# A change to a kernel

A Trainium2 kernel in Tile. Each change is traced through the code before it is run; then its result is given, and at the end why.

## The inputs

From the reference program:

~~~python
kernel_name = 'mk_cond_resid_d2_seqx_r2_6e4bb0'
_drawn_inputs = setup_inputs
def setup_inputs(seed: int=0):
    np.random.seed(seed)
    _w = jnp.asarray
    def _rec_inputs():
        import jax
        import jax.numpy as jnp
        _rk = jax.random.key(seed)
        x = -1.528e-05 + 0.9999 * jax.random.normal(jax.random.fold_in(_rk, 1), (128, 128, 512), jnp.float32)
        _lenS = 128 - jax.random.randint(jax.random.fold_in(_rk, 7), (128,), 0, max(1, 128 // 4) + 1, jnp.int32)
        _lenS2 = 128 - jax.random.randint(jax.random.fold_in(_rk, 8), (128,), 0, max(1, 128 // 4) + 1, jnp.int32)
        cond_1024 = -0.00608245 + 1.00131 * jax.random.normal(jax.random.fold_in(_rk, 11), (128, 512), jnp.float32)
        return (x, cond_1024)
    x, cond_1024 = _rec_inputs()
    def _L0_cond_setup():
        import jax, jax.numpy as jnp
        import numpy as np
        LATENT = 512
        key = jax.random.key(seed)
        k1, k2, k3, k4 = jax.random.split(key, 4)
        B, T, D = (64, 256, LATENT)
        h_t = jax.random.normal(k1, (B, D), dtype=jnp.float32)
        z = jax.random.normal(k2, (B, T, D), dtype=jnp.float32)
        bound = 1.0 / np.sqrt(2 * D)
        W = jax.random.uniform(k3, (D, 2 * D), minval=-bound, maxval=bound, dtype=jnp.float32)
        b = jax.random.uniform(k4, (D,), minval=-bound, maxval=bound, dtype=jnp.float32)
        alpha = jnp.full((D,), 0.1, dtype=jnp.float32)
        return {'h_t': h_t, 'z': z, 'W': W, 'b': b, 'alpha': alpha}
    _L0_cond_all = _L0_cond_setup()
    _L0_cond_in = {k: v for k, v in _L0_cond_all.items() if k in ('W', 'b', 'alpha')}
    del _L0_cond_all
    def _L1_cond_setup():
        import jax, jax.numpy as jnp
        import numpy as np
        N, T, D, H = (64, 256, 512, 512)
        key = jax.random.key(seed)
        k1, k2, k3, k4 = jax.random.split(key, 4)
        x = jax.random.normal(k1, (N, T, D), dtype=jnp.float32)
        h0 = jax.random.normal(k2, (N, H), dtype=jnp.float32)
        Wx = jax.random.normal(k3, (D, H), dtype=jnp.float32) / jnp.sqrt(jnp.float32(D))
        Wh = jax.random.normal(k4, (H, H), dtype=jnp.float32) / jnp.sqrt(jnp.float32(H))
        b = jnp.zeros((H,), dtype=jnp.float32)
        return {'x': x, 'h0': h0, 'Wx': Wx, 'Wh': Wh, 'b': b}
    _L1_cond_all = _L1_cond_setup()
    _L1_cond_in = {k: v for k, v in _L1_cond_all.items() if k in ('Wx', 'Wh', 'b')}
    del _L1_cond_all
    return {'x': x, 'cond_1024': cond_1024, 'L0_cond_W': _L0_cond_in['W'], 'L0_cond_b': _L0_cond_in['b'], 'L0_cond_alpha': _L0_cond_in['alpha'], 'L1_cond_Wx': _L1_cond_in['Wx'], 'L1_cond_Wh': _L1_cond_in['Wh'], 'L1_cond_b': _L1_cond_in['b']}
def setup_inputs(seed=0):
    import zlib
    import numpy as np
    out = dict(_drawn_inputs(seed))
    spreads = {'L0_cond_alpha': (0.10000000149011612, 0.6), 'L1_cond_b': (0.0, 0.1)}
    factors = {'L0_cond_b': 26.719}
    for name, (base, spread) in spreads.items():
        noise = np.random.default_rng([zlib.crc32(name.encode()), seed]).standard_normal(out[name].shape)
        drawn = base * np.exp(spread * noise) if base else spread * noise
        out[name] = jnp.asarray(drawn.astype(out[name].dtype))
    for name, factor in factors.items():
        out[name] = (out[name] * factor).astype(out[name].dtype)
    return out
~~~

## The kernel

This version passes the check below. Lines that stand in the diff are not repeated here, as marked.

~~~python
from contextlib import ExitStack
import concourse.bass as bass
import concourse.tile as tile
from concourse import mybir
from concourse._compat import with_exitstack
F32 = mybir.dt.float32
AF = mybir.ActivationFunctionType
ALU = mybir.AluOpType
@with_exitstack
def kernel_body(
    ctx: ExitStack,
    tc: tile.TileContext,
    x: bass.AP,
    cond: bass.AP,
    w0: bass.AP,
    b0: bass.AP,
    alpha: bass.AP,
    wx1: bass.AP,
    wh1: bass.AP,
    b1: bass.AP,
    out: bass.AP,
):
    nc = tc.nc
    N, T, D = x.shape
    P = 128
    C = D // P
    Q = 4
    S = 32
    G = 4
    H = G // 2
    NG = T // G
    AHEAD = 2 * G
    LAG = 2 * G + 1
    assert N == P and D == Q * C * S and T % G == 0
    const = ctx.enter_context(tc.tile_pool(name="const", bufs=1))
    xpool = ctx.enter_context(tc.tile_pool(name="xpool", bufs=5))
    opool = ctx.enter_context(tc.tile_pool(name="opool", bufs=3))
    tpool = ctx.enter_context(tc.tile_pool(name="tpool", bufs=5))
# ... lines 39 to 50 stand in the diff
        if t < 2 * G:
            return {
                2: [(0, 1, OUTER[6:])], 3: [(0, 2, OUTER[:2])], 4: [(0, 2, OUTER[2:4])],
                5: [(0, 2, OUTER[4:6])], 6: [(0, 2, OUTER[6:]), (1, 0, OUTER[:1])], 7: [(1, 0, OUTER[1:4])],
            }.get(t, [])
        if g == NG - 1:
            said = (
                [(1, g - 2, OUTER[4:])], [(1, g - 1, OUTER[:2])],
                [(1, g - 1, OUTER[2:4])], [(1, g - 1, OUTER[4:])],
            )[k]
        elif t >= T:
            said = [(1, NG - 1, (OUTER[0:1], OUTER[1:2], OUTER[2:3], OUTER[3:5], OUTER[5:])[t - T])] if t < T + 5 else []
        else:
            said = (
                [(1, g - 2, OUTER[4:])], [(0, g + 1, OUTER[:4])],
                [(0, g + 1, OUTER[4:])], [(1, g - 1, OUTER[:4])],
            )[k]
        return [x for x in said if 0 <= x[1] < NG]
    start, clock = [], 26.0
    for t in range(T + LAG + 4):
        start.append(clock)
# ... lines 72 to 78 stand in the diff
    o_view = out.rearrange("(a i) t (q r) -> t q i a r", i=S, q=Q)
    both = (nc.sync, nc.scalar)
    def load_x(t, engines=(nc.sync,)):
        x_in[t] = xpool.tile([P, C, P], F32, tag="x", name=f"x_{t}")
        for q in range(Q):
            engines[q % len(engines)].dma_start(out=x_in[t][q * S : (q + 1) * S], in_=x_view[t, q])
    def store(t, o):
        for q in range(Q):
            engine = both[q % 2] if t == T - 1 else nc.sync
            engine.dma_start(out=o_view[t, q], in_=o[q * S : (q + 1) * S])
    w_in = {}
    def load_w0(h, name):
        view = w0.rearrange("(a i) (h q r) -> h q i a r", i=S, h=2, q=Q)[h]
        tile_ = tpool.tile([P, C, G, P], F32, tag="T", name=f"{name}_in")
        w_in[name] = tile_.rearrange("p a m r -> p (a m) r")
        for q in range(Q):
            both[q % 2].dma_start(out=w_in[name][q * S : (q + 1) * S], in_=view[q])
    def load_w1(w, name):
        view = w.rearrange("(q c j) n -> q j c n", q=Q, c=C)
        tile_ = tpool.tile([P, C, G, P], F32, tag="T", name=f"{name}_in")
        w_in[name] = tile_.rearrange("p c m r -> p c (m r)")
        for q in range(Q):
            nc.sync.dma_start(out=w_in[name][q * S : (q + 1) * S], in_=view[q])
    rows = const.tile([S, 3, S], F32, tag="rows", name="rows")
# ... lines 103 to 109 stand in the diff
        for i, v in enumerate((b0, alpha, b1)):
            nc.gpsimd.dma_start(
                out=rows[: Q * C, i], in_=v.rearrange("(a j) -> a j", j=S)
            )
        cond_view = cond.rearrange("(a i) (q r) -> q i a r", i=S, q=Q)
        for q in range(Q):
            nc.gpsimd.dma_start(out=cond_in[q * S : (q + 1) * S], in_=cond_view[q])
    def small_vectors():
        nc.vector.transpose(turned, rows)
        for q in range(Q):
            nc.vector.tensor_copy(
                per_feature[q * S : (q + 1) * S], turned[:, :, q * C : (q + 1) * C]
            )
        nc.vector.tensor_scalar(leak, per_feature[:, 1], -1.0, 1.0, ALU.mult, ALU.add)
    def from_natural(dst, src):
        nc.vector.transpose(
            dst.rearrange("p c (a i) -> p c a i", i=S), src.rearrange("p a (c j) -> p c a j", j=S)
        )
    def to_natural(dst, src):
        nc.vector.transpose(
            dst.rearrange("p a (c j) -> p c a j", j=S), src.rearrange("p c (a i) -> p c a i", i=S)
        )
    def transpose_w0(w_T, name, kc):
        nc.vector.transpose(
            w_T[:, kc].rearrange("p m (q i) -> p m q i", i=S),
            w_in[name].rearrange("p (q m) (c j) -> p c m q j", q=Q, j=S)[:, kc],
        )
    def permute_w1(w_P, name, kc):
        nc.scalar.copy(
            w_P[:, kc].rearrange("p m (q j) -> p m q j", q=Q),
            w_in[name][:, kc].rearrange("p (q m j) -> p m q j", q=Q, m=C),
        )
    PAIRS = {
        "left": {1: (0, 0), 2: (0, 1), 4: (1, 1)}, "right": {1: (0, 0), 2: (1, 0), 3: (1, 1)},
# ... lines 144 to 157 stand in the diff
            6: (lambda: b(1, 1), lambda: out(0)),
            7: (lambda: b(1, 1), lambda: b(0, 1)),
# ... lines 160 to 250 stand in the diff
            for m in range(2):
                for c in range(C):
                    nc.tensor.matmul(
# ... lines 254 to 378 stand in the diff
            order = [(c, m) for c in range(C) for m in range(C)]
            if t > 0:
                order.sort(key=lambda p: (p[1] // 2, p[0], p[1]))
            for c, m in order:
                nc.tensor.matmul(
# ... lines 384 to 392 stand in the diff
        if k == 0:
            ring[g] = tpool.tile([P, C, G, P], F32, tag="T", name=f"T_{g}")
        from_natural(ring[g][:, :, k, :], x_in.pop(t))
    def at_of(t):
        g, k = divmod(t, G)
# ... lines 398 to 404 stand in the diff
            f = 2 * i + m
            nc.scalar.activation(
                gate[:, m], gate[:, m], AF.Sigmoid, bias=per_feature[:, 0, f : f + 1]
            )
    def mix0(t, i):
        gate = L0.state.pop((t, i))
        nc.vector.tensor_tensor(gate, gate, at_of(t)[:, two[i]], ALU.mult)
# ... lines 412 to 433 stand in the diff
        store(t, o)
    at(0.0, load_small)
    at(0.1, load_w0, 1, "wz")
    at(0.2, load_x, 0, both)
    for n, t in enumerate((4, 5, 6, 7)):
        at(0.3 + 0.01 * n, load_x, t, (both[t % 2],))
    at(0.4, load_w0, 0, "wh0")
    at(0.5, load_x, 1)
    at(12.5, small_vectors)
    at(9.5, prepare_x, 0)
    at(9.51, load_x, 2)
    for kc in range(C):
        at(10.0 + 0.6 * kc, transpose_w0, L0.w, "wz", kc)
    at(11.9, L0.input_product, 0)
    for t, time in ((4, 12.6), (5, 13.3), (6, 14.7), (7, 15.4)):
        at(time, prepare_x, t)
# ... lines 450 to 456 stand in the diff
    for kc in range(C):
        at(18.9 + 0.6 * kc, transpose_w0, L0.wh, "wh0", kc)
    at(start[0] + 1.0, prepare_x, 1)
    at(start[0] + 1.01, load_x, 3)
    at(start[0] + 1.02, load_w1, wx1, "wx")
    at(start[0] + 1.03, load_w1, wh1, "wh1")
    at(start[1] + 1.0, prepare_x, 2)
    at(start[2] + 1.0, prepare_x, 3)
    for kc in range(C):
# ... lines 466 to 474 stand in the diff
        if AHEAD <= t + AHEAD < T:
            at((now, start[0] + 2.0, start[0] + 3.0, start[1] + 3.0)[t] if t < G else now + 0.01, load_x, t + AHEAD)
        if t < T:
            for i in range(2):
                end = now + STATE * (1 + i) / 2
                at(now + STATE * i / 2, L0.state_product, t, i, h0)
# ... lines 481 to 489 stand in the diff
            now += STATE
        u = t - LAG
        if u >= 0:
            for i in range(2):
                end = now + STATE * (1 + i) / 2
# ... lines 495 to 538 stand in the diff
_INS = [
    "x", "cond_1024", "L0_cond_W", "L0_cond_b", "L0_cond_alpha",
    "L1_cond_Wx", "L1_cond_Wh", "L1_cond_b",
]
_OUTS = [((128, 128, 512), "float32")]
def kernel(**inputs):
    import numpy as _np
    import concourse.bacc as _bacc
    import concourse.tile as _tile
    from concourse import mybir as _mybir
    from concourse.bass_utils import run_bass_kernel_spmd as _run
    nc = _bacc.Bacc("TRN2", target_bir_lowering=False, num_devices=1)
    arrays, args = {}, []
    for name in _INS:
        a = _np.ascontiguousarray(inputs[name])
        arrays[f"in_{name}_dram"] = a
        args.append(nc.dram_tensor(f"in_{name}_dram", a.shape, _mybir.dt.from_np(a.dtype), kind="ExternalInput").ap())
    for i, (shape, dtype) in enumerate(_OUTS):
        dt = _mybir.dt.from_np(_np.dtype(dtype))
        args.append(nc.dram_tensor(f"out_{i}_dram", shape, dt, kind="ExternalOutput").ap())
    with _tile.TileContext(nc) as tc:
        kernel_body(tc, *args)
    r = _run(nc, [arrays], core_ids=[0])
    got = tuple(r.results[0][f"out_{i}_dram"] for i in range(len(_OUTS)))
    return got[0]
~~~

## The check

Each version is built for the chip and then run in the instruction-level simulator with its race detector on. The run must end, and the outputs must be finite and agree with the reference within bounds. A version can fail by a data race, a semaphore race, a deadlock, NaN or inf, wrong values, a read of memory that it has not written, or a refusal by the build. The simulator fills memory that was never written with NaN and refuses most reads of bytes that still belong to an earlier tile. Tile gives a tile its slot at its first write; tiles of one tag take their slots in the order in which the code first writes them, while other ready work may be reordered; a deadlock over slots is found when the kernel is built. The race detector takes semaphore waits and drains, with what follows from them, as order. Queue order serves between TensorE's matmuls and transposes, except in the row-tile case below; on another engine it does not order a compute instruction's write after an earlier compute instruction's read, whatever the distance. It also counts as data races, when nothing orders them, two engines on one PSUM bank and 32-partition quadrant, reads included; two matmuls from different row tiles of one tiling mode into one bank and quadrant; and two Pool instructions in which different Q7 cores both read or both write the same 16 partitions, the cores being counted from each operand's start partition. A wait on an engine's compute instruction covers its earlier compute instructions. Most reads of SBUF or PSUM bytes last written under another tensor's name are refused, padding included.

## Change 1, to the kernel above

~~~diff
--- before.py
+++ after.py
@@ -39,12 +39,13 @@
     spool = ctx.enter_context(tc.tile_pool(name="spool", bufs=1))
     cpool = ctx.enter_context(tc.tile_pool(name="cpool", bufs=1))
     hpool = ctx.enter_context(tc.tile_pool(name="hpool", bufs=2))
-    work = ctx.enter_context(tc.tile_pool(name="work", bufs=2))
     psum = ctx.enter_context(tc.tile_pool(name="psum", bufs=1, space=bass.MemoryType.PSUM))
     plan = []
     def at(time, fn, *args):
         plan.append((time, len(plan), fn, args))
     STATE, PRODUCT, DEEP = 3.57, 1.73, 1.56
+    def cost(layer, g):
+        return PRODUCT if (layer, g) == ("a", 1) else DEEP
     OUTER = 1, 2, 6, 5, 7, 3, 4
     def shares(t):
         g, k = divmod(t, G)
@@ -72,7 +73,7 @@
         layers = (t < T) + (t >= LAG)
         busy = STATE * layers + (STATE + 0.6 if t < G - 1 else 0.0)
         for layer, g, which in shares(t):
-            busy += (DEEP if layer == 0 and g > 1 else PRODUCT) * len(which)
+            busy += cost("ab"[layer], g) * len(which)
         clock += max(busy, STATE + (3.0 if t < T else 0.7))
     x_in = {}
     x_view = x.rearrange("(a i) t (q r) -> t q i a r", i=S, q=Q)
@@ -103,7 +104,7 @@
     turned = const.tile([S, 3, S], F32, tag="turned", name="turned")
     per_feature = const.tile([P, 3, C], F32, tag="per_feature", name="per_feature")
     leak = const.tile([P, C], F32, tag="leak", name="leak")
-    cond_in = work.tile([P, C, P], F32, tag="s", name="cond_in")
+    cond_in = opool.tile([P, C, P], F32, tag="o", name="cond_in")
     condT = const.tile([P, C, P], F32, tag="condT", name="condT")
     def load_small():
         nc.gpsimd.memset(rows, 0.0)
@@ -144,14 +145,15 @@
     }
     SUM = {5: 0, 6: 1, 7: 2, 3: 3}
     COMBINATION = {5: 0, 6: 1, 7: 2, 4: 3}
+    INNER = 1, 2, 6, 3, 7, 4, 5
     def sums(eng, out, a, which):
         one, two, op = {
             5: (lambda: a(1, 0), lambda: a(1, 1), ALU.add),
-            6: (lambda: out(0), lambda: a(0, 0), ALU.subtract),
+            6: (lambda: out(5), lambda: a(0, 0), ALU.subtract),
             7: (lambda: a(0, 0), lambda: a(1, 0), ALU.subtract),
-            3: (lambda: a(0, 1), lambda: out(1), ALU.subtract),
+            3: (lambda: a(0, 1), lambda: out(6), ALU.subtract),
         }[which]
-        eng.tensor_tensor(out(SUM[which]), one(), two(), op)
+        eng.tensor_tensor(out(which), one(), two(), op)
     def combinations(eng, out, b, which):
         one, two = {
             5: (lambda: b(0, 1), lambda: b(0, 0)),
@@ -160,91 +162,159 @@
             4: (lambda: b(1, 0), lambda: out(1)),
         }[which]
         eng.tensor_tensor(out(COMBINATION[which]), one(), two(), ALU.subtract)
-    banks = {}
-    def bank(tag, name):
-        banks[tag] = psum.tile([P, 4, P], F32, tag=tag, name=f"{tag}_{name}")
+    sets = {}
+    shared = {}
+    def pair_of(which):
+        return "56" if which in (5, 6) else "73"
+    def buffer(key, kind, shape):
+        if (key, kind) not in shared:
+            shared[key, kind] = spool.tile(shape, F32, tag=kind, name=f"{kind}_{key[0]}_{key[1]}")
+        return shared[key, kind]
     class Layer:
-        X, V, V2 = "B0", "B1", "A1"
-        def __init__(self, name):
-            self.name = name
-            self.S, self.kept, self.pre, self.state = {}, {}, {}, {}
+        def __init__(self, name, X, V):
+            self.name, self.X, self.V = name, X, V
+            self.kept, self.parts, self.state = {}, {}, {}
             self.w = const.tile([P, C, C, P], F32, tag=f"w{name}", name=f"w{name}")
             self.wh = const.tile([P, C, C, P], F32, tag=f"wh{name}", name=f"wh{name}")
             self.wc = const.tile([P, 4, 2, 2, P], F32, tag=f"wc{name}", name=f"wc{name}")
+            self.raw = const.tile([P, 3, 4, P], F32, tag=f"wr{name}", name=f"wr{name}")
+            self.nested = const.tile([P, 4, 4, P], F32, tag=f"wn{name}", name=f"wn{name}")
         def block(self, k, n):
             return self.w[:, 2 * k : 2 * k + 2, 2 * n : 2 * n + 2, :]
         def combine_weights(self, which, eng):
             combinations(eng, lambda j: self.wc[:, j], self.block, which)
+        def combine_raw(self, which, eng):
+            w = self.w.rearrange("p (k a) (n b) f -> p a b k n f", a=2, b=2)
+            combinations(eng, lambda j: self.raw[:, 0, j], lambda a, b: w[:, a, b, 0, 0], which)
+            combinations(eng, lambda j: self.raw[:, 1:3, j], lambda a, b: w[:, a, b, 1], which)
+        def combine_nested(self, which, eng):
+            combinations(eng, lambda j: self.nested[:, :, j], lambda a, b: self.wc[:, :, a, b], which)
         def act(self, g, i, k):
             return ring[g][:, 2 * k : 2 * k + 2, H * i : H * i + H, :]
-        def add_up(self, g, which):
-            if which == 5:
-                self.S[g] = spool.tile(
-                    [P, 4, 2, H, P], F32, tag=f"s{self.name}", name=f"s{self.name}_{g}"
+        def sum_of(self, g, which):
+            return buffer((self.name, g), "S" + pair_of(which), [P, 2, 2, H, P])[:, SUM[which] % 2]
+        def add_up(self, g, which, eng):
+            sums(eng, lambda j: self.sum_of(g, j), lambda i, k: self.act(g, i, k), which)
+        def add_up_raw(self, g, row, which, eng):
+            x = ring[g].rearrange("p (k a) (i b) n -> p b a i k n", a=2, b=2)
+            if row == 0:
+                out = buffer((self.name, g), "R12", [P, 2, 4, P])
+                sums(eng, lambda j: out[:, :, SUM[j]], lambda b, a: x[:, b, a, 0], which)
+            else:
+                out = buffer((self.name, g), "R4", [P, 4, P])
+                sums(eng, lambda j: out[:, SUM[j]], lambda b, a: x[:, b, a, 1, 1], which)
+        def add_up_nested(self, g, pair, which, eng):
+            S = shared[(self.name, g), "S" + pair]
+            out = buffer((self.name, g), "N" + pair, [P, 2, 4, P])
+            sums(eng, lambda j: out[:, :, SUM[j]], lambda b, a: S[:, :, a, b], which)
+        def left(self, g, outer, i=None):
+            if outer in SUM:
+                if i is None:
+                    return self.sum_of(g, outer)
+                if i in SUM:
+                    return shared[(self.name, g), "N" + pair_of(outer)][:, SUM[outer] % 2, SUM[i]]
+                b, a = PAIRS["left"][i]
+                return self.sum_of(g, outer)[:, a, b]
+            row, col = PAIRS["left"][outer]
+            if i is None:
+                return self.act(g, row, col)
+            if i in SUM:
+                r = shared[(self.name, g), "R12" if row == 0 else "R4"]
+                return r[:, col, SUM[i]] if row == 0 else r[:, SUM[i]]
+            b, a = PAIRS["left"][i]
+            return ring[g][:, 2 * col + a, 2 * row + b]
+        def right(self, outer, i=None):
+            if outer in COMBINATION:
+                o = COMBINATION[outer]
+                if i is None:
+                    return self.wc[:, o]
+                if i in COMBINATION:
+                    return self.nested[:, o, COMBINATION[i]]
+                return self.wc[(slice(None), o) + PAIRS["right"][i]]
+            k, n = PAIRS["right"][outer]
+            if i is None:
+                return self.block(k, n)
+            if i in COMBINATION:
+                return self.raw[:, k + n, COMBINATION[i]]
+            a, b = PAIRS["right"][i]
+            return self.w[:, 2 * k + a, 2 * n + b]
+        def multiply(self, g, outer, tag, first):
+            if first:
+                sets[tag] = psum.tile([P, 8, P], F32, tag=tag, name=f"{tag}_{self.name}_{g}_{outer}")
+            if (self.name, g) == ("a", 1):
+                ps = sets[tag][:, 0:4].rearrange("p (m h) b -> p m (h b)", m=2)
+                a, w = self.left(g, outer), self.right(outer)
+                for m in range(2):
+                    for c in range(2):
+                        nc.tensor.matmul(
+                            ps[:, m], w[:, c, m, :], a[:, c],
+                            start=first and m == 0 and c == 0, stop=c == 1, skip_group_check=True,
+                        )
+                return
+            for n, i in enumerate(INNER):
+                nc.tensor.matmul(
+                    sets[tag][:, n], self.right(outer, i), self.left(g, outer, i),
+                    start=first and n % 4 == 0, stop=True, skip_group_check=True,
                 )
-            sums(nc.gpsimd, lambda j: self.S[g][:, j], lambda i, k: self.act(g, i, k), which)
-        def left(self, g, i):
-            return self.S[g][:, SUM[i]] if i in SUM else self.act(g, *PAIRS["left"][i])
-        def right(self, i):
-            return self.wc[:, COMBINATION[i]] if i in COMBINATION else self.block(*PAIRS["right"][i])
-        def multiply(self, g, i, tag, first):
-            if first:
-                bank(tag, f"{self.name}_{g}_{i}")
-            ps = banks[tag].rearrange("p (m h) b -> p m (h b)", m=2)
-            a, w = self.left(g, i), self.right(i)
-            for m in range(2):
-                for c in range(2):
-                    nc.tensor.matmul(
-                        ps[:, m], w[:, c, m, :], a[:, c],
-                        start=first and m == 0 and c == 0, stop=c == 1, skip_group_check=True,
-                    )
-        def evacuate(self, dst, tag, half):
-            for m in range(2):
-                f = 2 * half + m
-                nc.scalar.activation(
-                    dst[:, 2 * m : 2 * m + 2], banks[tag][:, 2 * m : 2 * m + 2], AF.Identity,
-                    bias=per_feature[:, 2, f : f + 1],
+        def places(self, g):
+            return slice(0, 4 if (self.name, g) == ("a", 1) else 7)
+        def keep(self, g, i, tag):
+            self.kept[i] = spool.tile([P, 7, P], F32, tag=f"k_{i}", name=f"k{self.name}_{g}_{i}")
+            n = self.places(g)
+            nc.scalar.copy(self.kept[i][:, n], sets[tag][:, n])
+        def part(self, g, i, half):
+            if (g, i) not in self.parts:
+                name = "b" if g == 1 else self.name
+                self.parts[g, i] = cpool.tile(
+                    [P, 2, 7, P], F32, tag=f"c{name}_{i}", name=f"c{self.name}_{g}_{i}"
                 )
-        def keep(self, g, i, tag, half):
-            s = spool.tile([P, 4, P], F32, tag=f"k{self.name}_{i}", name=f"k{self.name}_{g}_{i}")
-            self.evacuate(s, tag, half)
-            self.kept[i] = s
-        def result(self, g, i, half):
-            self.pre[g, i, half] = cpool.tile(
-                [P, 4, P], F32, tag=f"c{self.name}_{i}{half}", name=f"c{self.name}_{g}_{i}{half}"
-            )
-            return self.pre[g, i, half]
+            return self.parts[g, i][:, half]
         def add(self, g, i, half, tag, kept):
-            nc.vector.tensor_tensor(self.result(g, i, half), banks[tag], self.kept[kept], ALU.add)
+            n = self.places(g)
+            nc.vector.tensor_tensor(self.part(g, i, half)[:, n], sets[tag][:, n], self.kept[kept][:, n], ALU.add)
         def last(self, g, tag):
-            self.evacuate(self.result(g, 1, 0), tag, 0)
+            n = self.places(g)
+            nc.scalar.copy(self.part(g, 1, 0)[:, n], sets[tag][:, n])
         def products(self, g, which, time):
-            X, V, V2 = self.X, self.V, self.V2
+            X, V = self.X, self.V
             plan_of = {
-                1: (X, True, self.keep, (g, "p1", X, 0)),
-                5: (V, True, self.keep, (g, "p5", V, 1)),
-                6: (X, False, self.keep, (g, "u2", X, 1)),
+                1: (X, True, self.keep, (g, "p1", X)),
+                5: (V, True, self.keep, (g, "p5", V)),
+                6: (X, False, self.keep, (g, "u2", X)),
                 3: (V, False, self.add, (g, 0, 1, V, "u2")),
                 7: (X, False, self.add, (g, 1, 1, X, "p5")),
-                2: (V2, True, self.add, (g, 0, 0, V2, "p1")),
+                2: (V, True, self.add, (g, 0, 0, V, "p1")),
                 4: (X, False, self.last, (g, X)),
             }
             for i in which:
                 tag, first, fn, args = plan_of[i]
                 at(time, self.multiply, g, i, tag, first)
-                time += PRODUCT
+                time += cost(self.name, g)
                 at(time + 0.05, fn, *args)
             return time
-        def from_inputs(self, t, half):
+        def gather(self, g, i, eng):
+            c = self.parts[g, i]
+            eng.tensor_tensor(c[:, :, 2:4], c[:, :, 2:4], c[:, :, 0:7:6], ALU.add)
+            eng.tensor_tensor(c[:, :, 4], c[:, :, 4], c[:, :, 2], ALU.add)
+        def terms(self, t, half):
             g, k = divmod(t, G)
-            return self.pre[g, k // H, half][:, k % H :: H]
+            c = self.part(g, k // H, half)
+            if (self.name, g) == ("a", 1):
+                return (c[:, k % H : 4 : H],)
+            if k % H == 0:
+                return c[:, 0:3:2], c[:, 1:4:2]
+            return c[:, 5:7], c[:, 4:5].broadcast_to([P, 2, P])
         def state_bank(self, t, half):
             self.state[t, half] = psum.tile(
                 [P, 2, P], F32, tag=f"r{half}{self.name}", name=f"r{half}{self.name}_{t}"
             )
             return self.state[t, half]
         def seed(self, t, half):
-            nc.scalar.copy(self.state_bank(t, half), self.from_inputs(t, half))
+            nc.scalar.copy(self.state_bank(t, half), self.terms(t, half)[0])
+        def seed_second(self, t, half):
+            for term in self.terms(t, half)[1:]:
+                ps = self.state[t, half]
+                nc.vector.tensor_tensor(ps, ps, term, ALU.add)
         def state_product(self, t, half, h):
             alone = (t, half) not in self.state
             ps = self.state_bank(t, half) if alone else self.state[t, half]
@@ -254,125 +324,6 @@
                         ps[:, m], self.wh[:, c, 2 * half + m, :], h[t - 1][:, c],
                         start=alone and m == 0 and c == 0, stop=c == C - 1, skip_group_check=True,
                     )
-    INNER = 1, 2, 6, 3, 7, 4, 5
-    class DeepLayer(Layer):
-        X, V, V2 = "A0", "B0", "B0"
-        def __init__(self, name):
-            super().__init__(name)
-            self.wi = const.tile([P, 2, 4, 4, P], F32, tag=f"wi{name}", name=f"wi{name}")
-            self.inner, self.parts = {}, {}
-        def combine_inner(self, kind, which, eng):
-            out = self.wi[:, kind]
-            if kind == 0:
-                w = self.w.rearrange("p (k a) (n b) f -> p a b k n f", a=2, b=2)
-                out = out.rearrange("p (k n) j f -> p j k n f", k=2)
-                combinations(eng, lambda j: out[:, j], lambda a, b: w[:, a, b], which)
-            else:
-                combinations(eng, lambda j: out[:, :, j], lambda a, b: self.wc[:, :, a, b], which)
-        def add_up_inner(self, g, kind, which, eng):
-            if kind == 0 and which == 5:
-                self.inner[g] = spool.tile([P, 2, 4, 4, P], F32, tag="inner", name=f"inner_{g}")
-            out = self.inner[g][:, kind]
-            if kind == 0:
-                x = ring[g].rearrange("p (k a) (i b) n -> p b a i k n", a=2, b=2)
-                out = out.rearrange("p (i k) j n -> p j i k n", i=2)
-                sums(eng, lambda j: out[:, j], lambda b, a: x[:, b, a], which)
-            else:
-                sums(eng, lambda j: out[:, :, j], lambda b, a: self.S[g][:, :, a, b], which)
-        def left_inner(self, g, outer, i):
-            if outer in SUM:
-                if i in SUM:
-                    return self.inner[g][:, 1, SUM[outer], SUM[i]]
-                b, a = PAIRS["left"][i]
-                return self.S[g][:, SUM[outer], a, b]
-            row, col = PAIRS["left"][outer]
-            if i in SUM:
-                return self.inner[g][:, 0, 2 * row + col, SUM[i]]
-            b, a = PAIRS["left"][i]
-            return ring[g][:, 2 * col + a, 2 * row + b]
-        def right_inner(self, outer, i):
-            if outer in COMBINATION:
-                o = COMBINATION[outer]
-                if i in COMBINATION:
-                    return self.wi[:, 1, o, COMBINATION[i]]
-                return self.wc[(slice(None), o) + PAIRS["right"][i]]
-            k, n = PAIRS["right"][outer]
-            if i in COMBINATION:
-                return self.wi[:, 0, 2 * k + n, COMBINATION[i]]
-            a, b = PAIRS["right"][i]
-            return self.w[:, 2 * k + a, 2 * n + b]
-        def multiply_deep(self, g, outer, tag, first):
-            for n, i in enumerate(INNER):
-                part, place = divmod(n, 4)
-                if first and place == 0:
-                    bank(f"{tag}{part}", f"{self.name}_{g}_{outer}")
-                nc.tensor.matmul(
-                    banks[f"{tag}{part}"][:, place], self.right_inner(outer, i),
-                    self.left_inner(g, outer, i),
-                    start=first and place == 0, stop=True, skip_group_check=True,
-                )
-        def halves(self, tag, other):
-            return ((banks[f"{tag}0"], other[:, 0:4]), (banks[f"{tag}1"][:, 0:3], other[:, 4:7]))
-        def keep_deep(self, g, i, tag):
-            self.kept[i] = spool.tile([P, 7, P], F32, tag=f"k{self.name}_{i}", name=f"k{self.name}_{g}_{i}")
-            for ps, s in self.halves(tag, self.kept[i]):
-                nc.scalar.copy(s, ps)
-        def part(self, g, i, half):
-            if (g, i) == (1, 1):
-                if (g, i, half) not in self.parts:
-                    self.parts[g, i, half] = opool.tile([P, C, P], F32, tag="o", name=f"c{self.name}_1{half}")
-                return self.parts[g, i, half]
-            if (g, i) == (1, 0) not in self.parts:
-                self.parts[1, 0] = spool.tile([P, 2, 4, H, P], F32, tag="sb", name=f"c{self.name}_10").rearrange(
-                    "p a b h n -> p a (b h) n"
-                )
-            if (g, i) not in self.parts:
-                self.parts[g, i] = cpool.tile(
-                    [P, 2, 7, P], F32, tag=f"c{self.name}_{i}", name=f"c{self.name}_{g}_{i}"
-                )
-            return self.parts[g, i][:, half]
-        def add_deep(self, g, i, half, tag, kept):
-            c = self.part(g, i, half)
-            k = self.kept[kept]
-            for (ps, out), (_, s) in zip(self.halves(tag, c), self.halves(tag, k)):
-                nc.vector.tensor_tensor(out, ps, s, ALU.add)
-        def last_deep(self, g, tag):
-            for ps, out in self.halves(tag, self.part(g, 1, 0)):
-                nc.scalar.copy(out, ps)
-        def products_deep(self, g, which, time):
-            plan_of = {
-                1: ("A", True, self.keep_deep, (g, "p1", "A")),
-                5: ("B", True, self.keep_deep, (g, "p5", "B")),
-                6: ("A", False, self.keep_deep, (g, "u2", "A")),
-                3: ("B", False, self.add_deep, (g, 0, 1, "B", "u2")),
-                7: ("A", False, self.add_deep, (g, 1, 1, "A", "p5")),
-                2: ("B", True, self.add_deep, (g, 0, 0, "B", "p1")),
-                4: ("A", False, self.last_deep, (g, "A")),
-            }
-            for i in which:
-                tag, first, fn, args = plan_of[i]
-                at(time, self.multiply_deep, g, i, tag, first)
-                time += DEEP
-                at(time + 0.05, fn, *args)
-            return time
-        def evacuate(self, dst, tag, half):
-            nc.scalar.copy(dst, banks[tag])
-        def result(self, g, i, half):
-            return self.part(g, i, half)[:, 0:4]
-        def gather(self, g, i, eng):
-            c = self.parts[g, i]
-            eng.tensor_tensor(c[:, :, 2:4], c[:, :, 2:4], c[:, :, 0:7:6], ALU.add)
-            eng.tensor_tensor(c[:, :, 4], c[:, :, 4], c[:, :, 2], ALU.add)
-        def seed_deep(self, t, half):
-            g, k = divmod(t, G)
-            c = self.part(g, k // H, half)
-            out = self.state_bank(t, half)
-            if g == 1:
-                nc.scalar.copy(out, c[:, k % H : 4 : H])
-            elif k % H == 0:
-                nc.vector.tensor_tensor(out, c[:, 0:3:2], c[:, 1:4:2], ALU.add)
-            else:
-                nc.vector.tensor_tensor(out, c[:, 5:7], c[:, 4:5].broadcast_to([P, 2, P]), ALU.add)
         def input_product(self, t):
             g, k = divmod(t, G)
             ps = [self.state_bank(t, half) for half in range(2)]
@@ -384,9 +335,9 @@
                     ps[m // 2][:, m % 2], self.w[:, c, m, :], ring[g][:, c, k],
                     start=c == 0 and m % 2 == 0, stop=False, skip_group_check=True,
                 )
-    L0, L1 = DeepLayer("a"), Layer("b")
+    L0, L1 = Layer("a", "A", "B"), Layer("b", "B", "A")
     ring = {}
-    h0, h1, s0 = {-1: condT}, {-1: condT}, {}
+    h0, h1 = {-1: condT}, {-1: condT}
     two = (slice(0, 2), slice(2, 4))
     def prepare_x(t):
         g, k = divmod(t, G)
@@ -398,7 +349,6 @@
         return ring[g][:, :, k]
     def gate0(t, i):
         if i == 0:
-            s0[t] = work.tile([P, C, P], F32, tag="s", name=f"s_{t}")
             h0[t] = hpool.tile([P, C, P], F32, tag="h0", name=f"h0_{t}")
         gate = L0.state[t, i]
         for m in range(2):
@@ -412,22 +362,22 @@
         for m in range(2):
             f = 2 * i + m
             nc.vector.scalar_tensor_tensor(
-                s0[t][:, f], h0[t - 1][:, f], leak[:, f : f + 1], gate[:, m], ALU.mult, ALU.add
+                h0[t][:, f], h0[t - 1][:, f], leak[:, f : f + 1], gate[:, m], ALU.mult, ALU.add
             )
     def tanh0(t, i):
-        nc.scalar.activation(h0[t][:, two[i]], s0[t][:, two[i]], AF.Tanh)
-    def residual(t, i, h):
-        r = at_of(t)[:, two[i]]
-        nc.gpsimd.tensor_tensor(r, r, h[t][:, two[i]], ALU.add)
+        nc.scalar.activation(h0[t][:, two[i]], h0[t][:, two[i]], AF.Tanh)
+    def residual(t, h):
+        nc.gpsimd.tensor_tensor(at_of(t), at_of(t), h[t], ALU.add)
     def tanh1(t, i):
         if i == 0:
             h1[t] = hpool.tile([P, C, P], F32, tag="h1", name=f"h1_{t}")
         ps = L1.state.pop((t, i))
         if t == 0:
-            first = work.tile([P, 2, P], F32, tag="first", name=f"first_{i}")
-            nc.vector.tensor_tensor(first, ps, L1.from_inputs(t, i), ALU.add)
-            ps = first
-        nc.scalar.activation(h1[t][:, two[i]], ps, AF.Tanh)
+            for term in L1.terms(t, i):
+                nc.vector.tensor_tensor(ps, ps, term, ALU.add)
+        for m in range(2):
+            f = 2 * i + m
+            nc.scalar.activation(h1[t][:, f], ps[:, m], AF.Tanh, bias=per_feature[:, 2, f : f + 1])
     def finish(t):
         o = opool.tile([P, C, P], F32, tag="o", name=f"o_{t}")
         to_natural(o, at_of(t))
@@ -450,7 +400,7 @@
     for i, time in ((5, 14.0), (6, 16.1), (7, 16.8), (4, 17.5)):
         at(time, L0.combine_weights, i, nc.vector)
     for i, time in ((5, 16.2), (6, 17.4), (3, 18.7), (7, 20.0)):
-        at(time, L0.add_up, 1, i)
+        at(time, L0.add_up, 1, i, nc.gpsimd)
     L0.products(1, OUTER[:1], 14.4)
     L0.products(1, OUTER[1:6], 17.4)
     at(18.2, from_natural, condT, cond_in)
@@ -466,9 +416,29 @@
         at(start[3] + 0.1 + 0.4 * kc, permute_w1, L1.w, "wx", kc)
         at(start[5] + 0.1 + 0.4 * kc, permute_w1, L1.wh, "wh1", kc)
     for n, i in enumerate((5, 6, 7, 4)):
-        at(start[1] + 1.3 * n, L0.combine_inner, 0, i, nc.gpsimd)
-        at(start[2] + 1.3 * n, L0.combine_inner, 1, i, nc.gpsimd)
-        at(start[5] + 1.0 + 1.3 * n, L1.combine_weights, i, nc.gpsimd)
+        at(start[1] + 1.3 * n, L0.combine_raw, i, nc.gpsimd)
+        at(start[2] + 1.3 * n, L0.combine_nested, i, nc.gpsimd)
+        at(start[4] + 1.3 * n, L1.combine_weights, i, nc.gpsimd)
+        at(start[5] + 3.0 + n, L1.combine_raw, i, nc.vector)
+        at(start[5] + 1.3 * n, L1.combine_nested, i, nc.gpsimd)
+    for n, i in enumerate((5, 6, 3, 7)):
+        at(start[3] + 0.5 * n, L0.add_up, 2, i, nc.gpsimd)
+        for row in range(2):
+            at(start[2] + 5.6 + 0.1 * n, L0.add_up_raw, 2, row, i, nc.vector)
+        for pair in ("56", "73"):
+            at(start[3] + 4.4 + 0.1 * n, L0.add_up_nested, 2, pair, i, nc.vector)
+        at(start[6] + 1.0 + n, L1.add_up, 0, i, nc.gpsimd)
+        at(start[5] + 4.0 + 0.1 * n, L1.add_up_raw, 0, 0, i, nc.vector)
+        at(start[7] + 1.0 + 0.1 * n, L1.add_up_raw, 0, 1, i, nc.vector)
+        at(start[7] + 0.9 + 0.1 * n, L1.add_up_nested, 0, "56", i, nc.vector)
+        at(start[7] + 5.0 + 0.1 * n, L1.add_up_nested, 0, "73", i, nc.vector)
+    def sum_up(layer, g, a, b, c, late=9.0):
+        for n, i in enumerate((5, 6, 3, 7)):
+            at((a, a, b, b)[n] + late + 0.1 * n, layer.add_up, g, i, nc.gpsimd)
+            at(b + 0.1 + 0.01 * n, layer.add_up_raw, g, 0, i, nc.vector)
+            at(b + (3.3, 3.31, 5.1, 5.11)[n], layer.add_up_nested, g, "56", i, nc.vector)
+            at(c + 0.1 + 0.01 * n, layer.add_up_nested, g, "73", i, nc.vector)
+            at(c + (3.3, 3.31, 5.1, 5.11)[n], layer.add_up_raw, g, 1, i, nc.vector)
     for t in range(T + LAG):
         g, k = divmod(t, G)
         now = start[t]
@@ -481,9 +451,10 @@
                 at(end + 0.05, gate0, t, i)
                 at(end + 0.5, mix0, t, i)
                 at(end + 1.75, tanh0, t, i)
-                at(end + 2.3, residual, t, i, h0)
                 if G <= t + 1 < T:
-                    at(end + (1.85 if g == 1 or t + 1 == G else 1.66), L0.seed_deep, t + 1, i)
+                    at(end + 1.85, L0.seed, t + 1, i)
+                    at(now + 6.5, L0.seed_second, t + 1, i)
+            at(end + 1.8, residual, t, h0)
             now += STATE
         if t < G - 1:
             at(now + 0.6, L0.input_product, t + 1)
@@ -495,44 +466,33 @@
                 at(now + STATE * i / 2, L1.state_product, u, i, h1)
                 at(end + 0.05, tanh1, u, i)
                 if u + 1 < T:
-                    due = min(now + STATE + 2 * PRODUCT + 0.1, start[t + 1] - 0.05)
-                    at(end + 0.5 if (u + 1) % G else due, L1.seed, u + 1, i)
-                at(end + 0.6, residual, u, i, h1)
-            at(start[t + 1] + 0.6 if u + 1 < T else end + 1.4, finish, u)
+                    if (u + 1) % G:
+                        copy, add = end + 0.6, end + 1.05
+                    else:
+                        copy, add = (start[t + 1] + x if t + 1 < T else start[t + 1] - 0.02 for x in (0.05, 1.4))
+                    at(copy, L1.seed, u + 1, i)
+                    at(add, L1.seed_second, u + 1, i)
+            at(end + 0.7, residual, u, h1)
+            at(start[t + 1] + 6.35 if t + 1 < T else end + 1.4, finish, u)
             now += STATE
         for layer, group, which in shares(t):
-            if layer == 1:
-                now = L1.products(group, which, now)
-            elif group == 1:
-                now = L0.products(group, which, now)
-            else:
-                now = L0.products_deep(group, which, now)
+            now = (L0, L1)[layer].products(group, which, now)
         if t < G:
             at((start[1] + 5.5, start[1] + 6.3, start[2] + 1.1, start[2] + 5.5)[t], prepare_x, t + AHEAD)
         elif t + AHEAD < T:
-            at(start[t + 1] + 0.7, prepare_x, t + AHEAD)
+            at(start[t] + 6.3, prepare_x, t + AHEAD)
         if k == G - 1 and 2 <= g + 1 < NG:
-            for i in range(2):
-                at(start[t] + 0.3 + 5.9 * i, L0.gather, g + 1, i, nc.vector)
-        if k == 0 and t > 0:
-            a, b = start[t], start[t + 1]
-            if g + 1 < NG:
-                for i, pool, raw, nested in (
-                    (5, a + 1.5, a + 1.45, b + 1.45), (6, a + 7.0, a + 5.8, b + 5.8),
-                    (3, a + 9.0, a + 6.5, b + 6.5), (7, a + 10.0, a + 7.2, b + 7.2),
-                ):
-                    n = (5, 6, 3, 7).index(i)
-                    if t == G:
-                        pool, raw, nested = start[3] + 0.5 * n, start[2] + 5.6 + 0.1 * n, start[3] + 4.4 + 0.1 * n
-                    elif t == 2 * G:
-                        pool, nested = a + (1.5, 3.0, 4.3, 6.0)[n], b + (0.2, 0.9, 7.3, 7.4)[n]
-                    at(pool, L0.add_up, g + 1, i)
-                    at(raw, L0.add_up_inner, g + 1, 0, i, nc.vector)
-                    at(nested, L0.add_up_inner, g + 1, 1, i, nc.vector)
-            if 0 <= g - 1 < NG:
-                for n, i in enumerate((5, 6, 3, 7)):
-                    one, after = start[t + 1 + n // 2], start[t + 2 + n // 2]
-                    at(one + (0.04, 0.55)[n % 2] * (after - one), L1.add_up, g - 1, i)
+            at(start[t] - 0.9, L0.gather, g + 1, 0, nc.vector)
+            at(start[t + 1] - 0.9, L0.gather, g + 1, 1, nc.vector)
+        if k == 1 and 0 <= g - 2 < NG:
+            at(start[t] - (0.9 if t < T else 0.03), L1.gather, g - 2, 0, nc.vector)
+            at(start[t] + 1.0 if t >= T else start[t + 1] - 0.9, L1.gather, g - 2, 1, nc.vector)
+        if k == 0 and 3 <= g + 1 < NG:
+            sum_up(L0, g + 1, start[t], start[t + 1], start[t + 2])
+        if k == 2 and 1 <= g - 1 < NG - 2:
+            sum_up(L1, g - 1, start[t], start[t + 1], start[t + 2])
+        if t in (T - G, T):
+            sum_up(L1, g - 1, start[t], start[t], start[t + 1], 0.01)
     with tc.manual_schedule():
         for _, _, fn, args in sorted(plan, key=lambda p: p[:2]):
             fn(*args)
~~~

### Trace

1. The hunks, in order.
 - Pools: `work` goes; `cost` is added.
 - `busy` uses `cost`, which moves every `start[t]`.
 - `cond_in` moves to `opool`, tag `o`.
 - `sums` indexes `out` by product number.
 - `Layer`/`DeepLayer` merge: PSUM tags `A`, `B` of [P,8,P]; `spool` tags `S56`, `S73`, `R12`, `R4`, `N56`, `N73`, `k_*`, shared by both layers, bufs=1; `cpool` tags `ca_*`, `cb_*`; new const tiles `raw`, `nested`.
 - `h0` replaces `s0`; `residual` covers a whole step; the L1 bias moves to `tanh1`.
 - The plan: new sum times; `seed` plus `seed_second`; `finish` at `start[t + 1] + 6.35`; `prepare_x` at `start[t] + 6.3`; `gather` for L1.

2. PSUM space. `A` and `B` take 8·128·4 = 4096 bytes, two banks each. `r0a`, `r1a`, `r0b`, `r1b` take one each. Total 8 banks, which fits exactly.

3. SBUF space, per partition in bytes.
 - Layer const: 2·(8192+8192+8192+6144+8192) = 77824.
 - Other const: 384+384+48+16+2048 = 2880.
 - `xpool` 10240, `opool` 6144, `tpool` 5·8192 = 40960.
 - `spool`: 4096·2 + 4096 + 2048 + 4096·2 + 3·3584 = 33280.
 - `cpool` 4·7168 = 28672; `hpool` 8192.
 - Sum 208192, near 203.3 KiB, against about 208 KiB (212992) from the Trainium skill's SBUF page. Small padding fits in the roughly 4,600 left.

4. Do accumulation bits survive the two-bank product tile? `start=first and n % 4 == 0` marks places 0 and 4, one per bank; other places then find clear bits and overwrite. For ("a",1), only places 0 to 3 are used, with one start. On X the order is 1, 6, 7, 4; on V it is 2, 5(first), 3. The evacuation of product n is traced at `time + 0.05`, after the next product on the other tag and before the next on its own. It closes.

5. Does a seed in PSUM accumulate? `seed` copies by ScalarE, then `seed_second` runs `nc.vector.tensor_tensor(ps, ps, term, ALU.add)`: one PSUM input, one SBUF input, fp32, legal. The bits of all 256 columns are set by `input_product` (L0) or by the `alone` products at L1 step 0; engine writes leave bits alone, as the PSUM page of the Trainium skill states. `now + 6.5` precedes `start[t+1]`, which is at least `now + 6.57`. It closes.

6. Are the combined terms right? Places hold products 1,2,6,3,7,4,5. `gather` adds places 0 and 6 into 2 and 3, then place 2 into 4. Even steps: 0+1 and 2+3; odd: 5+4 and 6+4. That is Winograd's result. For ("a",1), `c[:, k % H : 4 : H]` reads places k%H and k%H+2, all written.

7. Are `cpool` slots freed in time? L0 `ca_1` of group g is last read by the `seed_second` traced at start[4g+2]+6.5; the next `add` of product 7 is at start[4g+2]+7.14+1.56+0.05 = 8.75. `cb_1` at the end: step 119 is seeded at start[127]+8.19, group 30 writes at +8.75. L1 group 0 takes `cb_0` at t=7, after L0 group 1's last read at t=4. It closes.

8. Are the shared sums freed in time? Middle group g: L0 reads `S56` at t=4g+1, L1 writes it at start[4g+2]+9.0. L0 reads `S73` at start[4g+2]+7.14 and later; L1 writes it at start[4g+3]+9.2. The reverse turn is similar, e.g. L1 reads `R4` at t=4g+4 and L0 rewrites it at start[4g+6]+3.3.
 The tail differs: `sum_up(L1, g - 1, start[t], start[t], start[t + 1], 0.01)` at t=124 first writes `S73` for group 30 at start[124]+0.21, while group 29's products 7 and 3 read the old tile at start[124]+7.14. The writer is Pool, the readers TensorE; those products need no later Pool result. A Pool wait could cover it, so no cycle follows by itself.

9. Are the ring slots freed in time? `tpool` keeps `bufs=5`, tag `T`. `prepare_x` opens a tile when k is 0: `ring[g] = tpool.tile(...)`, first written by `from_natural` on VectorE. The four weight tiles are done by start[5]+1.3, so at T_4 (t=8) the five slots hold T_0 to T_4.
 T_5 is first written by `prepare_x(20)`, planned by t=12 at start[12]+6.3. One of T_0..T_4 must be free.

10. When is T_0 released? Its last step is 3; `u = t - LAG` with LAG 9 gives t=12. `residual(3, h1)` is at end+0.7 = start[12]+7.84. `finish(3)` runs `to_natural(o, at_of(t))`, a VectorE transpose reading T_0, at start[13]+6.35. Both follow the T_5 write in the plan. T_1 to T_4 are needed longer still.
 Before the change, `finish(3)` was at start[13]+0.6 and `prepare_x(20)` at start[13]+0.7: release, then reuse.

11. Can the order be rescued? The plan is emitted sorted, under `with tc.manual_schedule():`. In plan order, the VectorE transpose writing T_5 waits for T_0's release, which includes a VectorE transpose queued behind it. VectorE is strict FIFO per the Trainium skill's PSUM page, so that wait never ends. If the builder moved the ready `finish(3)` ahead, no data dependency would forbid it: `finish(3)` needs nothing of T_5. What `manual_schedule` permits is not printed; its name and the sorted plan point to the order as written.

12. Correction to step 8's weight: the tail `S73` inversion is across engines and matters only if the builder refuses any slot whose release is traced later. The ring inversion is on one engine and comes much earlier, at t=12.

13. Remaining places. `cond_in` is read at 18.2, long before any `finish` takes `o`. The in-place `tanh0` on `h0[t]` is ordinary tracked work. L1 gathers at the end, start[133]−0.03, come after product 3's `add` at start[132]+5.18 and before the seed at −0.02. L1's raw, nested and combined weights are all planned before product 1 of t=6.

14. Weighing. Values, banks, bits and space hold up. The first fault met is the T_5 slot: five live tiles, five slots, and the releasing read placed later on the same engine. It recurs every group. The forecast is a slot deadlock found at build, with the doubt resting on whether the builder may reorder.

Verdict before the run: it deadlocks (chance of passing: 30 in 100).

### Result

The version deadlocked.

~~~text
DeadlockException: Deadlock detected!
Tile T_5_1339 (needed by I-1340, InstStreamTranspose from kernel.py::126) is waiting for a slot of tag 'T' of pool 'tpool' (bufs=5); all of that tag's slots are held by T_0_145, T_1_180, T_2_379, T_3_586, T_4_877.
If the tiles on a line above must be live at the same time, raise bufs= for their tag or give some of them another tag.
  line 519, in kernel: with _tile.TileContext(nc) as tc:
~~~

## Trying a fix

Steps 9 to 11 found this: `T_5_1339` is the tile of `prepare_x(20)` at start[12]+6.3, and `I-1340` its VectorE transpose. Holder `T_0_145` needs `finish(3)` at start[13]+6.35 on that engine. The `prepare_x` line must follow `finish`, whose place the change chose.

~~~diff
--- before.py
+++ after.py
@@ -481,5 +481,5 @@
             at((start[1] + 5.5, start[1] + 6.3, start[2] + 1.1, start[2] + 5.5)[t], prepare_x, t + AHEAD)
         elif t + AHEAD < T:
-            at(start[t] + 6.3, prepare_x, t + AHEAD)
+            at(start[t + 1] + 6.4, prepare_x, t + AHEAD)
         if k == G - 1 and 2 <= g + 1 < NG:
             at(start[t] - 0.9, L0.gather, g + 1, 0, nc.vector)
~~~

`finish(3)` at start[13]+6.35 now precedes `prepare_x(20)` at +6.4, and each later group repeats that order. The last step of group g+1 is ready at start[4g]+6.4, before its `add_up` at start[4g]+9.0 and its raw sums at start[4g+1]+0.1, since steps are at least 6.57 apart. `xpool` holds one more load at once within five slots; space is unchanged. The late `S73` reuse at t=124 stays a cross-engine wait without a visible cycle. Left-out lines remain the main doubt. Chance of passing: 80 in 100.

The patched version passed the check.

The run confirms that reuse planned after `finish` removes the deadlock, though the patched version was not run on a chip. The patch cures the fault and adds no needless order; it gives up the change's place for `prepare_x` in step t, which was a whole step and 0.1 earlier. Moving both calls early in step t + 1, `finish` first as before the change, should also remove the inversion, but that was not run. The late `S73` reuse was left in and the check passed, so it does not stop the build.

## Why change 1 failed

A slot is free only when the last use of its old tile is done. If every slot of the tag is held and each holder's last use stands behind the new tile's first write in the same engine's fixed order, the wait cannot end. The rule comes from Tile's slot handling and the sorted plan under `manual_schedule`.

Before the change `finish` was planned at start[t + 1] + 0.6 and `prepare_x` at start[t + 1] + 0.7, so a margin of 0.1 kept the release ahead of the reuse.

On a chip. The build stops while the instructions are being ordered, so no program exists and nothing reaches a chip.

The trace in hindsight. The forecast was right, for the right cause; steps 9 to 11 decided it. Three side remarks are false, and none bears on the verdict. Step 1 says that `cost` moves every `start[t]`, but `start[0]` to `start[6]` stay, since the first product with a changed cost is layer 1's at t = 6. Step 4 says that each evacuation comes after the next product on the other tag; for the last product of a step it is planned before the next step's products. Step 13 puts the last L1 gathers at start[133] − 0.03, before the seed at −0.02, but that holds only for part 0; part 1 is gathered at start[133] + 1.0, after the copy of product 4 at start[132] + 6.74 and before its own seeds. The totals 8 banks and 208192 bytes recount correctly.

Step 11 rested on a guess about `manual_schedule`; the result settles that the builder did not move `finish(3)` ahead.

Step 8's tail inversion is settled too. The patched version still plans the first write of group 30's `S73` at start[124] + 0.21, before group 29's products at start[124] + 7.14 and 8.70, and it passed. Step 12 was right to give it less weight: Pool waits there for TensorE, and those products need no later Pool result.

To carry over. When a change moves the last use of a rotating tile later in a fixed schedule, or the first write that needs its slot earlier, compare the two places, for every tile beyond `bufs`, above all where both run on one engine.
